# A change to a kernel

A Trainium2 kernel in Tile. Each change is traced through the code before it is run; then its result is given, and at the end why.

## The inputs

The reference program's inputs, by name, type and shape:

~~~text
x: float32 [4, 512, 128]
ctx_1024: float32 [4, 77, 128]
mask_1x1xSxS2_ik1: int32 [1, 1, 512, 77]
mask_BxS2_bf1: bool [4, 77]
L0_attn_W_charge: float32 [1, 128]
L0_attn_b_charge: float32 [1]
L0_attn_W_shell: float32 [64, 128]
L0_attn_b_shell: float32 [64]
L0_attn_omega: float32 [32, 64]
L0_attn_rff_bias: float32 [32]
L0_attn_W_combine: float32 [64, 320]
L0_attn_W_v: float32 [128, 128]
L0_attn_b_v: float32 [128]
L0_attn_W_out: float32 [128, 128]
L0_attn_b_out: float32 [128]
L0_attn_log_temp: float32 []
L0_xattn_w_q: float32 [128, 128]
L0_xattn_w_k: float32 [128, 128]
L0_xattn_w_v: float32 [128, 128]
L0_xattn_w_o: float32 [128, 128]
L0_ffn_W_r: float32 [128, 128]
L0_ffn_W_k: float32 [128, 128]
L0_ffn_W_v: float32 [128, 128]
L0_ffn_mu_r: float32 [128]
L0_ffn_mu_k: float32 [128]
L1_attn_w_qkv: float32 [384, 128]
L1_attn_w_proj: float32 [128, 128]
L1_attn_b_proj: float32 [128]
L1_xattn_W: float32 [128, 256]
L1_xattn_b: float32 [128]
L1_ffn_ln_g: float32 [128]
L1_ffn_ln_b: float32 [128]
L1_ffn_router_w: float32 [128, 8]
L1_ffn_up_W: float32 [8, 128, 512]
L1_ffn_up_b: float32 [8, 512]
L1_ffn_down_W: float32 [8, 512, 128]
L1_ffn_down_b: float32 [8, 128]
L1_ffn_spec0_W: float32 [2, 512, 512]
L1_ffn_spec0_b: float32 [2, 512]
L1_ffn_ln0_g: float32 [2, 512]
L1_ffn_ln0_b: float32 [2, 512]
L1_ffn_spec1a_W: float32 [2, 512, 256]
L1_ffn_spec1a_b: float32 [2, 256]
L1_ffn_spec1b_W: float32 [2, 256, 512]
L1_ffn_spec1b_b: float32 [2, 512]
L1_ffn_ln1_g: float32 [2, 512]
L1_ffn_ln1_b: float32 [2, 512]
L1_ffn_spec2_W: float32 [2, 512, 512]
L1_ffn_spec2_b: float32 [2, 512]
L2_attn_Wq: float32 [128, 128]
L2_attn_bq: float32 [128]
L2_attn_Wk: float32 [128, 128]
L2_attn_bk: float32 [128]
L2_attn_Wv: float32 [128, 128]
L2_attn_bv: float32 [128]
L2_attn_Wo: float32 [128, 128]
L2_attn_bo: float32 [128]
L2_xattn_g_x: float32 [128]
L2_xattn_b_x: float32 [128]
L2_xattn_g_l: float32 [128]
L2_xattn_b_l: float32 [128]
L2_xattn_w_q: float32 [128, 512]
L2_xattn_w_kv: float32 [128, 1024]
L2_xattn_w_out: float32 [512, 128]
L2_xattn_g_o: float32 [128]
L2_xattn_b_o: float32 [128]
L2_ffn_clip_x: float32 [1]
L2_ffn_clip_down: float32 [1]
L2_ffn_w_gate: float32 [352, 128]
L2_ffn_w_up: float32 [352, 128]
L2_ffn_w_down: float32 [128, 352]
L3_attn_w_qkv: float32 [384, 128]
L3_attn_w_proj: float32 [128, 128]
L3_xattn_Wq: float32 [128, 128]
L3_xattn_bq: float32 [128]
L3_xattn_Wk: float32 [128, 128]
L3_xattn_bk: float32 [128]
L3_xattn_Wv: float32 [128, 128]
L3_xattn_bv: float32 [128]
L3_xattn_Wo: float32 [128, 128]
L3_xattn_bo: float32 [128]
L3_ffn_router_w: float32 [8, 128]
L3_ffn_experts_bias: float32 [8]
L3_ffn_w1: float32 [8, 128, 256]
L3_ffn_w3: float32 [8, 128, 256]
L3_ffn_w2: float32 [8, 256, 128]
L3_ffn_sw1: float32 [1, 128, 256]
L3_ffn_sw3: float32 [1, 128, 256]
L3_ffn_sw2: float32 [1, 256, 128]
~~~

## The kernel

This version passes the check below. Parts that the changes do not touch are left out, as marked.

~~~python
import math
from contextlib import ExitStack, contextmanager
import numpy as np
import concourse.bass as bass
import concourse.tile as tile
from concourse import mybir
from concourse.masks import make_identity
F32 = mybir.dt.float32
F32R = mybir.dt.float32r
BF16 = mybir.dt.bfloat16
I32 = mybir.dt.int32
U8 = mybir.dt.uint8
AF = mybir.ActivationFunctionType
ALU = mybir.AluOpType
AX = mybir.AxisListType
PSUM = bass.MemoryType.PSUM
DRAM = bass.MemoryType.DRAM
B, N, D, L = 4, 512, 128, 77
NT = N // 128
EPS = 1e-5
RT8 = 8.0 ** -0.5
RW = D + 2
FAR = float(1 << 20)
PARTS = ((0, 128), (128, 128), (256, 96))
RND = 12582912.0
CAP1 = (512, 256, 256, 1024, 512, 512, 256, 1536)
def T(a):
    return np.ascontiguousarray(np.asarray(a).T)
def layout(i):
    A = {}
    x = np.asarray(i["x"]).reshape(B * N, D)
    A["xk"] = np.ascontiguousarray(x.reshape(B, NT, 128, D).transpose(2, 0, 1, 3))
    A["xT"] = T(x).reshape(D, B, N)
    ctx = np.asarray(i["ctx_1024"])
    A["cT"] = np.ascontiguousarray(ctx.transpose(2, 0, 1))
    A["ck"] = np.ascontiguousarray(ctx.transpose(1, 0, 2))
    A["maskT"] = T(np.asarray(i["mask_1x1xSxS2_ik1"])[0, 0])
    A["cmaskT"] = T(np.asarray(i["mask_BxS2_bf1"])).view(np.uint8)
    A["cmask"] = np.ascontiguousarray(np.asarray(i["mask_BxS2_bf1"])).view(np.uint8).reshape(1, B * L)
    def pack(name, parts):
        A[name] = np.ascontiguousarray(np.concatenate([np.asarray(p) for p in parts], axis=1))
# ... lines 42 to 44 left out
    A["om4"] = np.ascontiguousarray(np.tile(T(om), (1, 4)))
# ... lines 46 to 73 left out
    def col(nm, v):
        v = np.asarray(v).reshape(-1)
        k = -(-v.size // 128)
        c = np.zeros((128, k), np.float32)
        c.T.reshape(-1)[: v.size] = v
        c = np.zeros((k, 128), np.float32)
        c.reshape(-1)[: v.size] = v
        names[nm] = (sum(q.shape[1] for q in cols), k)
        cols.append(c.T)
    col("bc", np.repeat(np.asarray(i["L0_attn_b_charge"]), 128))
    col("rffb", np.tile(np.asarray(i["L0_attn_rff_bias"]), 4))
# ... lines 85 to 108 left out
    def row(nm, v):
        v = np.asarray(v).reshape(1, -1)
        rn[nm] = (sum(q.shape[1] for q in rows), v.shape[1])
        rows.append(v)
    row("bsh", i["L0_attn_b_shell"])
    row("bv0", i["L0_attn_b_v"])
# ... lines 115 to 131 left out
class K:
    def __init__(self, tc, A, names, rn, ctx):
        self.tc, self.nc, self.A, self.names, self.rn, self.ctx = tc, tc.nc, A, names, rn, ctx
        self.uid = 0
        p = lambda **k: ctx.enter_context(tc.tile_pool(**k))
        self.cp = p(name="const", bufs=1)
        self.sp = p(name="state", bufs=1)
        self.wk, self.mm, self.ne = None, self.mm1, 8
        self.dr = p(name="dr", bufs=1, space=DRAM)
    def nm(self, s="t"):
        self.uid += 1
        return f"{s}_{self.uid}"
    def c(self, shape, dt=F32, tag=None):
        tag = tag or self.nm("c")
        return self.cp.tile(list(shape), dt, tag=tag, name=self.nm(tag))
    def t1(self, shape, dt=F32, pool=None):
        return (pool or self.wk).tile(list(shape), dt, tag=self.nm("t1"), name=self.nm("t1"), bufs=1)
    def w(self, shape, tag, dt=F32, bufs=None):
        kw = {} if bufs is None else {"bufs": bufs}
        return self.wk.tile(list(shape), dt, tag=tag, name=self.nm(tag), **kw)
    def st(self, shape, tag, dt=F32, bufs=None):
        kw = {} if bufs is None else {"bufs": bufs}
        return self.sp.tile(list(shape), dt, tag=tag, name=self.nm(tag), **kw)
    def et(self):
        return self.w([128, N], "e", bufs=self.ne)
    def ring(self):
        r = (self.sm, self.sx, self.pa, self.sm, self.ot, self.sx, self.sm, self.mm1)
        self.rpos = getattr(self, "rpos", -1) + 1
        return r[self.rpos % 8]()
    def mm1(self):
        if not self.nb["mm"]:
            return self.pa()
        return self.ps.tile([128, 512], F32, tag="mm", name=self.nm("mm"), bufs=self.nb["mm"])
    def pa(self):
        return self.ps.tile([128, 512], F32, tag="pa", name=self.nm("pa"), bufs=self.nb["pa"])
    def sm(self):
        return self.ps.tile([128, 512], F32, tag="sm", name=self.nm("sm"), bufs=self.nb["sm"])
    def sx(self):
        return self.ps.tile([128, 512], F32, tag="sx", name=self.nm("sx"), bufs=self.nb["sx"])
    def ot(self):
        return self.ps.tile([128, 512], F32, tag="ot", name=self.nm("ot"), bufs=self.nb["ot"])
    def dram(self, shape, dt, tag, bufs=1):
        return self.dr.tile(list(shape), dt, tag=tag, name=self.nm(tag), bufs=bufs)
    def col(self, nm, p=128, j=0):
        o, k = self.names[nm]
        return self.cols[:p, o + j : o + j + 1]
    def row(self, nm):
        o, k = self.rn[nm]
        return self.rows[:, o : o + k]
    def rowb(self, nm, t):
        o, k = self.rn[nm]
        return self.rows[:, o : o + k].unsqueeze(1).to_broadcast([128, t, k])
# ... lines 184 to 211 left out
    def load(self, nm, tag=None):
        t = self.t1(self.A[nm].shape)
        self.nc.scalar.dma_start(t, self.A[nm])
        return t
    def rstd(self, v, n, p=128):
        nc = self.nc
        r = self.w([128, 4], "rs", bufs=4)[:p, :n]
        nc.vector.tensor_scalar(r, v, EPS, None, op0=ALU.add)
        nc.gpsimd.tensor_tensor(r, r, self.nhalf[:p, :n], ALU.pow)
        return r
    def norm_stats(self, y, n, w, p=128):
        nc = self.nc
        s6 = self.w([128, 4, 6], "s6", bufs=3)[:p, :n]
        mv = self.w([128, 4, 2], "mv", bufs=3)[:p, :n]
        for t in range(n):
            nc.vector.bn_stats(s6[:, t], y[:, t])
            nc.vector.bn_aggr(mv[:, t], s6[:, t])
        return mv
    def apply_norm(self, o, y, mv, r):
        for t in range(NT):
            self.nc.vector.tensor_scalar(o[:, t], y[:, t], mv[:, t, 0:1], r[:, t : t + 1], op0=ALU.subtract, op1=ALU.mult)
    def transpose4(self, src, ps=None, n=4):
        p = (ps or self.mm)()
        for t in range(n):
            self.nc.tensor.transpose(p[:, t * 128 : (t + 1) * 128], src[:, t], self.ident)
        return p
    def finish(self, b, y, last=False):
        nc = self.nc
        mv = self.norm_stats(y, NT, D)
        r = self.rstd(mv[:, :, 1], NT)
        xk = self.w([128, NT, D], "xo") if last else self.st([128, NT, D], f"xk{b}")
        self.apply_norm(xk, y, mv, r)
        if last:
            nc.sync.dma_start(self.A["out"].rearrange("(b t p) d -> b p t d", b=B, p=128)[b], xk)
            return
        self.xk[b] = xk
        yield
        p = self.transpose4(xk)
        xT = self.st([128, N], f"xT{b}")
        nc.scalar.copy(xT, p)
        self.xT[b] = xT
        yield
    def residual(self, b, p, bias=None, last=False):
        nc = self.nc
        x = self.xk[b]
        if bias is not None:
            xb = self.w([128, NT, D], "xb")
            nc.gpsimd.tensor_tensor(xb, x, self.rowb(bias, NT), ALU.add)
            x = xb
        y = self.w([128, NT, D], "y")
        nc.vector.tensor_tensor(y, p.rearrange("p (t d) -> p t d", d=D), x, ALU.add)
        yield
        yield from self.finish(b, y, last)
    def tok_out(self, lhsT, w):
        p = self.mm()
        for t in range(NT):
            self.nc.tensor.matmul(p[:, t * 128 : (t + 1) * 128], lhsT[:, t * 128 : (t + 1) * 128], w, start=True, stop=True)
        return p
    @contextmanager
    def outer(self, name):
        with self.tc.tile_pool(name="o_" + name, bufs=1, reuse_waits="tile") as p:
            self.wk = p
            yield p
    @contextmanager
    def phase(self, name, bufs=2, pa=1, sm=3, sx=2, ot=1, mm=1):
        with self.tc.tile_pool(name="w_" + name, bufs=bufs, reuse_waits="tile") as p:
            self.wk = p
            with self.banks(pa, sm, sx, ot, mm):
                yield
    @contextmanager
    def banks(self, pa=1, sm=3, sx=2, ot=1, mm=1):
        self.nb = dict(pa=pa, sm=sm, sx=sx, ot=ot, mm=mm)
        with self.tc.tile_pool(name=self.nm("ps"), bufs=1, space=PSUM, reuse_waits="tile") as q:
            self.ps = q
            yield
    def run(self, layers):
        has = lambda *n: any(k in layers for k in n)
        if has("l1_ffn", "l3_ffn"):
            self.route_init()
        if has("l0_attn"):
            with self.phase("p0", B):
                self.mm = self.ring
                self.l0_attn()
                self.mm = self.mm1
        ls = [n for n in layers if n in ("l0_xattn", "l0_ffn", "l1_attn", "l1_xattn")]
        if has("l1_ffn"):
            ls.append("l1_route")
        if ls:
            with self.phase("p1"):
                if has("l0_xattn", "l1_attn"):
                    self.stacks(3, 8)
                    self.fill_stacks(8, 80)
                run_items([getattr(self, n)() for n in ls])
        with self.outer("x5") as x5:
            with self.outer("x2") as x2:
                self.middle(has, x2, x5)
            with self.outer("s6"):
                if has("l3_attn", "l3_xattn"):
                    self.stacks(3, 8)
                if has("l2_ffn"):
                    with self.phase("p5"):
                        self.mm = self.ring
                        self.l2_ffn()
                        self.mm = self.mm1
                if has("l3_attn", "l3_xattn", "l3_ffn"):
                    with self.tc.tile_pool(name="w_p6", bufs=2, reuse_waits="tile") as self.wk:
                        self.ne = 6
                        with self.banks(sm=2, ot=2):
                            if has("l3_attn", "l3_xattn"):
                                self.fill_stacks(8)
                            self.l3_items(layers, [self.l3_attn()] if has("l3_attn") else [])
                        self.ne = 8
        if has("l3_ffn"):
            with self.phase("p7"):
                self.l3_experts()
        if has("l3_attn"):
            bad = self.nc.values_load(self.bad, min_val=0, max_val=1)
            with self.tc.If(bad > 0):
                with self.phase("p8", sm=2, mm=2):
                    self.stacks(3, 8)
                    self.fill_stacks(8)
                    self.l3_items(layers, [], self.clipped_attn())
                if has("l3_ffn"):
                    with self.phase("p9"):
                        self.l3_experts()
    def middle(self, has, x2, x5):
        if has("l1_ffn", "l2_xattn", "l2_ffn"):
            with self.phase("p2"):
                self.mm = self.ring
                if has("l2_ffn"):
                    self.l2_ffn_prep(x5)
                if has("l1_ffn"):
                    self.l1_experts()
                if has("l2_xattn"):
                    self.l2_xattn_prep(x2)
                self.mm = self.mm1
        if has("l1_ffn", "l2_attn"):
            with self.phase("p3"):
                pre = self.l1_combine if has("l1_ffn") else None
                if has("l2_attn"):
                    self.stacks(3, 16)
                    self.fill_stacks(16)
                    run_items([self.l2_attn(pre)])
                else:
                    run_items([(None, None, None, (pre, 1))])
        if has("l2_xattn"):
            with self.phase("p4", pa=2, sm=3, sx=2, mm=0):
                run_items([self.l2_xattn()], False, self.tc, (0, 0, 0, 0))
    def l3_items(self, layers, items, pre=None):
        if "l3_xattn" in layers:
            items.append(self.l3_xattn(pre))
        elif pre:
            items.append((None, None, None, pre))
        if "l3_ffn" in layers:
            items.append(self.l3_route())
        if items:
            run_items(items)
        if "l3_ffn" not in layers:
            self.store()
    def store(self):
        for b in range(B):
            self.nc.sync.dma_start(self.A["out"].rearrange("(b t p) d -> b p t d", b=B, p=128)[b], self.xk[b])
    def l0_attn_prep(self):
        nc, A = self.nc, self.A
        self.wa0 = self.load("w_a0")
        self.om4 = self.load("om4")
        self.wcm = self.t1([128, 3, 64])
        nc.scalar.dma_start(self.wcm[:, 0:2], A["wcm"][0:256].rearrange("(c p) k -> p c k", p=128))
        nc.scalar.dma_start(self.wcm[0:64, 2], A["wcm"][256:320])
        rs = math.sqrt(2.0 / 64.0) * math.sqrt(math.exp(-0.5))
        for m in range(5):
            mag = float(np.sqrt(np.float32(abs(1.0 / math.factorial(m))) + np.float32(1e-10)))
            s = self.wcm[64 * (m % 2) : 64 * (m % 2) + 64, m // 2]
            nc.vector.tensor_scalar(s, s, mag * rs, None, op0=ALU.mult)
        self.abias = self.t1([128, 1])
        nc.vector.tensor_copy(self.abias, self.col("rffb"))
        for s in (0, 64):
            nc.vector.tensor_scalar(self.abias[s : s + 32], self.abias[s : s + 32], math.pi / 2, None, op0=ALU.add)
        lt = self.col("ltemp")
        s = self.t1([128, 4])
        nc.vector.tensor_scalar(s[:, 0:1], lt, -1.0, None, op0=ALU.mult)
        nc.vector.tensor_tensor(s[:, 1:2], lt, s[:, 0:1], ALU.min)
        nc.scalar.activation(s[:, 2:3], s[:, 1:2], AF.Exp)
        nc.scalar.activation(s[:, 2:3], s[:, 2:3], AF.Ln, bias=1.0)
        nc.vector.tensor_scalar(s[:, 3:4], lt, 0.0, 0.1, op0=ALU.max, op1=ALU.add)
        nc.vector.tensor_tensor(s[:, 3:4], s[:, 3:4], s[:, 2:3], ALU.add)
        nc.vector.reciprocal(s[:, 3:4], s[:, 3:4])
# ... lines 399 to 401 left out
    def l0_attn(self):
# ... lines 403 to 405 left out
        def one(b):
# ... lines 407 to 422 left out
            yield
            nc.vector.tensor_scalar(ss, ss, 1e-24, None, op0=ALU.max)
            nc.gpsimd.tensor_tensor(ss, ss, self.nhalf[:, :NT], ALU.pow)
            nc.vector.tensor_tensor(sh, sh, ss.unsqueeze(2).to_broadcast([128, NT, 64]), ALU.mult)
# ... lines 427 to 447 left out
            nc.vector.scalar_tensor_tensor(u, k, -(2 * math.pi - hi), u, op0=ALU.mult, op1=ALU.add)
            nc.vector.tensor_scalar(u, u, 3.1415925, -3.1415925, op0=ALU.min, op1=ALU.max)
            q2 = self.w([128, N], "q2")
            nc.gpsimd.tensor_tensor(q2, qb, qb, ALU.mult)
# ... lines 452 to 461 left out
            p = self.mm()
            nc.tensor.matmul(p[:64], self.wcm[:, 0], f0, start=True, stop=False)
            nc.tensor.matmul(p[:64], self.wcm[:, 1], f2, start=False, stop=False)
            nc.tensor.matmul(p[:64], self.wcm[:64, 2], f4, start=False, stop=True)
            ph = self.w([64, 2, N], "ph")
            for s in range(2):
# ... lines 468 to 470 left out
            for t in range(NT):
                n = (t + 1) * 128
                p = self.mm()
                nc.tensor.matmul(p[:, :n], ph[:, 0, t * 128 : n], ph[:, 1, :n], start=True, stop=False)
                nc.tensor.matmul(p[:, t * 128 : n], self.identb, self.causq, start=False, stop=True)
                m = self.w([128, 3], "m0", bufs=8)
                nc.vector.tensor_reduce(m[:, 0:1], p[:, :n], AX.X, ALU.max, negate=True)
                e = self.w([128, N], "e0")
                nc.scalar.activation(e[:, :n], p[:, :n], AF.Exp, bias=m[:, 0:1], accum_out=m[:, 1:2])
# ... lines 480 to 495 left out
    def stacks(self, nslot, dk):
        nc = self.nc
        nz = 2 if dk == 8 else 1
        self.stk = [(self.t1([128, 8, N], BF16), self.t1([128, 8, nz, N], BF16)) for _ in range(nslot)]
        self.va = [self.t1([128, NT, 128 // dk, 32]) for _ in range(2)]
        self.nitem = 0
    def fill_stacks(self, dk, soon=0):
        nc = self.nc
        nz = 2 if dk == 8 else 1
        one2 = float(np.array([0x3F803F80], np.uint32).view(np.float32)[0])
        for i, (q, k) in enumerate(self.stk):
            if i < 2:
                nc.gpsimd.memset(self.va[i], 0.0)
# ... lines 509 to 520 left out
    def fill(self, dst, src):
        r, _, n = dst.shape
        self.nc.sync.dma_start(dst, src[:r, :n].unsqueeze(1).to_broadcast([r, 8, n]))
    def take(self):
        i = self.nitem % len(self.stk)
        self.nitem += 1
        return (*self.stk[i], self.va[(self.nitem - 1) % 2])
    def stack(self, dst, f, dk, n, tag, rev):
        nc = self.nc
        H = 128 // dk
# ... lines 531 to 549 left out
    def max_rows(self, m, q, dk, parts):
        nc = self.nc
        nz = 2 if dk == 8 else 1
        H = 8 * nz
# ... lines 554 to 557 left out
        for i in range(parts):
            c = self.w([16, N], f"mrow{i}", BF16)[:H]
            nc.vector.tensor_copy(c, rest)
            for z in range(nz):
                R = 64 * z + 6 * dk + i
# ... lines 563 to 595 left out
    def weigh(self, o, q, k, nk, parts, va, mask=None):
        nc = self.nc
        R = 112 + parts
# ... lines 599 to 625 left out
        os = self.w([128, N], "os")
# ... lines 627 to 636 left out
    def headsT(self, o):
        p = self.transpose4(o)
        oT = self.w([128, N], "oT")
        self.nc.scalar.copy(oT, p)
        return oT
    def values(self, va, lhsT, w, nk, dk, bias=None):
        nc = self.nc
        H = 128 // dk
# ... lines 645 to 670 left out
        some = self.t1([128, N])
# ... lines 672 to 677 left out
        nc.vector.tensor_scalar(some, some, RT8, None, op0=ALU.mult)
# ... lines 679 to 695 left out
        def m(b):
            q, k, va = st[b]
            self.values(va, self.cT[:, b], w[:, 256:384], L, 8)
            yield from self.row_max(q, k, L, 2, (mb, idr))
        def c(b):
            q, k, va = st[b]
            st[b] = o = self.w([128, NT, 128], "on")
            yield from self.weigh(o, q, k, L, 2, va, mb)
        def d(b):
            p = self.tok_out(self.headsT(st[b]), w[:, 384:512])
            yield
            yield from self.residual(b, p)
# ... lines 708 to 744 left out
        def a(b):
            q, k, va = st[b] = self.take()
            for dst, o, sc, tag, rev in ((k, 128, 1.0, "k", True), (q, 0, RT8, "q", False)):
                p = self.pa()
                nc.tensor.matmul(p, w[:, o : o + 128], self.xT[b], start=True, stop=True)
                f = self.w([128, N], "f")
                nc.scalar.mul(f, p, sc)
                yield
                self.stack(dst, f, 8, N, tag, rev)
                yield
        def m(b):
            q, k, va = st[b]
            self.values(va, self.xT[b], w[:, 256:384], N, 8)
            yield from self.row_max(q, k, N, 2)
        def c(b):
            q, k, va = st[b]
            st[b] = o = self.w([128, NT, 128], "on")
            yield from self.weigh(o, q, k, N, 2, va)
        def d(b):
            p = self.tok_out(self.headsT(st[b]), w[:, 384:512])
            yield
            yield from self.residual(b, p, "bp1")
# ... lines 767 to 783 left out
        def c(b):
            p = self.mm()
            for t in range(NT):
                ts = slice(t * 128, (t + 1) * 128)
                nc.tensor.matmul(p[:, ts], self.xT[b][:, ts], w[:, 0:128], start=True, stop=False)
                nc.tensor.matmul(p[:, ts], one, cb[:, b], start=False, stop=True)
            yield from self.residual(b, p)
# ... lines 791 to 795 left out
        it = self.c([128, 8], I32)
        nc.gpsimd.iota(it, pattern=[[1, 8]], base=0, channel_multiplier=0)
# ... lines 798 to 832 left out
        it = self.iota8.unsqueeze(1).to_broadcast([128, NT, 8])
# ... lines 834 to 866 left out
    def after(self, i, j, sync=True):
        c = mybir.DependencyClass.Sync if sync else mybir.DependencyClass.NoSync
        self.tc.add_manual_dep(i.ins, j.ins.name, mybir.DependencyInfo(c, mybir.DependencyReason.DATA), reason="rows of the experts")
    def free(self, i, key):
        self.tc.declare_no_dep(i.ins, group=key, reason="different rows")
        self.tc.add_to_no_dep_group(key, i.ins)
    def scatter(self, out, src, ix, key, done, last):
        i = self.nc.gpsimd.indirect_dma_start(
            out=out, out_offset=bass.IndirectOffsetOnAxis(ap=ix, axis=0), in_=src, in_offset=None, bounds_check=last, oob_is_err=False
        )
        if len(done) == 1:
            self.tc.add_to_no_dep_group(key, done[0].ins)
            self.tc.add_to_no_dep_group(key, i.ins)
        if len(done) > 1:
            self.free(i, key)
            self.after(i, done[0], False)
        done.append(i)
    def routing(self, n):
        r = type("Routing", (), {})()
        r.tag, r.w, r.sx, r.sy = 100.0 * n, [None] * B, [], []
        r.y = self.dram([2 * B * N, D], F32, f"y{n}")
        return r
    def send(self, r, b, rows, fx, ix):
        self.nc.vector.tensor_copy(rows[:, :, D], self.tok[:, b * NT : (b + 1) * NT])
        self.nc.vector.tensor_scalar(rows[:, :, D + 1], fx[:, :, 0], r.tag, None, op0=ALU.add)
        for t in range(NT):
            for a in range(2):
                self.scatter(self.xr, rows[:, t], ix[:, t, a : a + 1], f"x{r.tag}", r.sx, 8 * B * N - 1)
    def fetch(self, r, x, rows):
        i = self.nc.sync.dma_start(x, self.xr[rows].rearrange("(p t) d -> p t d", p=128))
        for k in r.sx:
            self.after(i, k)
    def give(self, r, o, x, e, n):
        nc = self.nc
        u, d = self.w([128, NT], "gu")[:, :n], self.w([128, NT], "gd")[:, :n]
        ix = self.w([128, NT], "gix", I32, bufs=8)[:, :n]
        nc.vector.tensor_scalar(u, x[:, :, D + 1], r.tag, FAR, op0=ALU.is_lt, op1=ALU.mult)
        nc.vector.scalar_tensor_tensor(d, x[:, :, D + 1], e, x[:, :, D], op0=ALU.not_equal, op1=ALU.add)
        nc.vector.tensor_tensor(ix, d, u, ALU.add)
        for t in range(n):
            self.scatter(r.y, o[:, t], ix[:, t : t + 1], f"y{r.tag}", r.sy, 2 * B * N - 1)
    def results(self, r, b):
        g = self.w([128, NT, 2, D], "res")
        i = self.nc.scalar.dma_start(g, r.y[2 * b * N : 2 * (b + 1) * N].rearrange("(t p a) d -> p t a d", p=128, a=2))
        for k in r.sy:
            self.after(i, k)
        return g
    def l1_route(self):
        nc = self.nc
        R = self.r1 = self.routing(1)
# ... lines 917 to 939 left out
    def weights1(self, e):
        nc, A = self.nc, self.A
        kd, a = e % 4, e // 4
        W = {"up": self.w([128, 512], "wup"), "dn": self.w([128, 4, D], "wdn"), "db": self.w([128, D], "wdb")}
# ... lines 944 to 1028 left out
    def l1_experts(self):
# ... lines 1030 to 1048 left out
        some = nc.values_load(oi[:, 8:9], min_val=0, max_val=16)
# ... lines 1050 to 1056 left out
        W = {}
        def one(e, o, n):
            if o == 0:
                W[e] = self.weights1(e)
            yield
            yield from self.expert1(e, W[e], slice(e * B * N + o, e * B * N + o + n), n)
        blocks = [(e, o, min(512, CAP1[e] - o)) for e in (3, 0, 1, 2, 7, 4, 5, 6) for o in range(0, CAP1[e], 512)]
        window([lambda k=k: one(*k) for k in blocks], 2)
    def l1_combine(self, b):
        nc = self.nc
        g = self.results(self.r1, b)
        w = self.r1.w[b]
        y = self.w([128, NT, D], "y")
        for t in range(NT):
            nc.vector.scalar_tensor_tensor(y[:, t], g[:, t, 0], w[:, t, 0:1], self.xk[b][:, t], op0=ALU.mult, op1=ALU.add)
            nc.vector.scalar_tensor_tensor(y[:, t], g[:, t, 1], w[:, t, 1:2], y[:, t], op0=ALU.mult, op1=ALU.add)
        nc.gpsimd.tensor_tensor(y, y, self.xk[b], ALU.add)
        yield
        yield from self.finish(b, y)
# ... lines 1076 to 1085 left out
        def a(b):
            if pre:
                yield from pre(b)
            q, k, va = st[b] = self.take()
            for dst, o, sc, bias, tag, rev in ((k, 128, 1.0, self.col("bk2"), "k", True), (q, 0, 0.25, bq, "q", False)):
                p = self.pa()
                nc.tensor.matmul(p, w[:, o : o + 128], self.xT[b], start=True, stop=True)
                f = self.w([128, N], "f")
                nc.scalar.activation(f, p, AF.Identity, bias=bias, scale=sc)
                yield
                self.stack(dst, f, dk, N, tag, rev)
                yield
# ... lines 1098 to 1152 left out
        def d(b):
            p = self.tok_out(self.headsT(st[b]), w[:, 384:512])
            yield
            yield from self.residual(b, p, "bo2")
        return (a, 8), (m, 5), (c, 6), (d, 4)
    def split_r(self, hi, lo, src, eng=None):
        self.nc.scalar.copy(hi, src)
        (eng or self.nc.gpsimd).tensor_tensor(lo, src, hi.bitcast(F32), ALU.subtract)
# ... lines 1161 to 1200 left out
    def l2_xattn(self):
        nc, A = self.nc, self.A
        H, NP = 8, N + L + 1
        wh, wl, wo, cn, mrow, mcol, one, ones = self.x2
        NS = 3
        sl = []
        for _ in range(NS):
            t = (self.t1([128, 2, N], F32R), self.t1([65, 2, N], F32R), self.t1([128, 2, NP], F32R), self.t1([65, 2, NP], F32R))
            sl.append(t)
            f1 = self.w([128, 2 * NP], "f1", bufs=1)
            nc.vector.memset(f1[64:65], 1.0)
            nc.vector.tensor_copy(t[3][64:65].rearrange("p h n -> p (h n)"), f1[64:65])
        kvs, vs, outs, sums = {}, {}, {}, {}
        def a(j):
# ... lines 1215 to 1232 left out
            def proj(p, o, c):
                for n, (ww, kk) in enumerate(three):
                    nc.tensor.matmul(p, ww[:, o, i * 128 : (i + 1) * 128], kk[:, c], start=n == 0, stop=n == 2)
            p = self.pa()
# ... lines 1237 to 1260 left out
            if i == 0:
                v = vs[b] = self.w([128, 5, 512], "v2")
                for c in range(5):
                    kn = 128 if c < 4 else L + 1
                    p = self.pa()
                    cs = slice(c * 128, c * 128 + kn)
                    for n, (ww, kk) in enumerate(three):
                        nc.tensor.matmul(p[:kn], kk[:, cs], ww[:, 2], start=n == 0, stop=n == 2)
                    nc.scalar.copy(v[:kn, c], p[:kn])
                    yield
        def m(j):
# ... lines 1272 to 1274 left out
            for hh in range(2):
                for t in range(NT):
                    ts = slice(t * 128, (t + 1) * 128)
                    p = self.sm()
                    nc.tensor.matmul(p, Q1[:, hh, ts], K1[:, hh, :N], start=True, stop=True)
                    nc.vector.tensor_reduce(m[:, 0, hh, t : t + 1], p, AX.X, ALU.max, negate=True)
                    yield
                p = self.sm()[:, : NT * (L + 1)].rearrange("p (t k) -> p t k", t=NT)
                for t in range(NT):
                    ts = slice(t * 128, (t + 1) * 128)
                    nc.tensor.matmul(p[:, t], Q1[:, hh, ts], K1[:, hh, N:], start=True, stop=False)
                    nc.tensor.matmul(p[:, t], one, mrow[:, b], start=False, stop=True)
                nc.vector.tensor_reduce(m[:, 1, hh], p, AX.X, ALU.max, negate=True)
                yield
            nc.vector.tensor_tensor(m[:, 0], m[:, 0], m[:, 1], ALU.min)
            mT = self.sm()
            nc.tensor.transpose(mT[:8, :128], m[:, 0].rearrange("p h t -> p (h t)"), self.ident)
# ... lines 1292 to 1295 left out
        def c(j):
# ... lines 1297 to 1301 left out
            def scores(c):
# ... lines 1303 to 1305 left out
                for hh in range(2):
                    s = self.sx()
                    nc.tensor.matmul(s[:kn], K1[:, hh, cs], Q1[:, hh], start=True, stop=False)
                    nc.tensor.matmul(s[:kn], K2[:, hh, cs], Q2[:, hh], start=False, stop=True)
                    e = self.et()
                    if c < 4:
                        nc.scalar.activation(e[:kn], s[:kn], AF.Exp)
                    else:
                        nc.scalar.activation(e[:kn], s[:kn], AF.Exp, bias=mcol[:, b : b + 1])
                    ee.append(e)
                return ee
            nxt = scores(0)
# ... lines 1318 to 1343 left out
            yield
        def d(j):
            b, i = j // 4, j % 4
            es, oT = sums[j], outs[j]
            p = self.mm()
            for hh in range(2):
                for t in range(NT):
                    nc.tensor.matmul(p[:, hh * NT + t : hh * NT + t + 1], es[:, hh, t * 128 : (t + 1) * 128], ones[:, 0:1], start=True, stop=True)
            rc = self.w([128, 2, NT], "rc2")
            nc.vector.reciprocal(rc, p[:, :8].rearrange("p (h t) -> p h t", h=2))
            rx = self.w([128, NT, 2, 64], "rx")
            nc.vector.tensor_copy(rx, rc.rearrange("p h t -> p t h").unsqueeze(3).to_broadcast([128, NT, 2, 64]))
            yield
            p = self.transpose4(rx.rearrange("p t j d -> p t (j d)"))
            nc.vector.tensor_tensor(oT, p, oT, ALU.mult)
            yield
            if i < 3:
                return
            p = self.mm()
            for t in range(NT):
                ts = slice(t * 128, (t + 1) * 128)
                for n in range(4):
                    nc.tensor.matmul(p[:, ts], outs[4 * b + n][:, ts], wo[:, n], start=n == 0, stop=n == 3)
            pv = p.rearrange("p (t d) -> p t d", t=NT)
            mv = self.norm_stats(pv, NT, D)
            r = self.rstd(mv[:, :, 1], NT)
            xb = self.w([128, NT, D], "xb")
            nc.gpsimd.tensor_tensor(xb, self.xk[b], self.rowb("bo", NT), ALU.add)
            yield
            y = self.w([128, NT, D], "y")
            for t in range(NT):
                nc.vector.tensor_scalar(y[:, t], pv[:, t], mv[:, t, 0:1], r[:, t : t + 1], op0=ALU.subtract, op1=ALU.mult)
            nc.gpsimd.tensor_tensor(y, y, self.rowb("go", NT), ALU.mult)
            nc.gpsimd.tensor_tensor(y, y, xb, ALU.add)
            yield
            yield from self.finish(b, y)
        return (a, 12), (m, 22), (c, 11), (d, 4), 4 * B
    def max_all(self, m, n):
        nc = self.nc
        p = self.mm()
        nc.tensor.transpose(p[:1, :n], m, self.ident[:n, :n])
        r = self.w([1, 1], "mxall")
        nc.vector.tensor_reduce(r, p[:1, :n], AX.X, ALU.max)
        one = self.w([1, 128], "mxone")
        nc.vector.memset(one, 1.0)
        p = self.mm()
        nc.tensor.matmul(p[:, 0:1], one, r, start=True, stop=True)
        o = self.w([128, 1], "mxo")
        nc.vector.tensor_copy(o, p[:, 0:1])
        return o
    def quantize(self, dst, src, rs, tmp, act=False):
        nc = self.nc
        nc.vector.tensor_scalar(tmp, src, rs, RND, op0=ALU.mult, op1=ALU.add)
        nc.vector.tensor_scalar(tmp, tmp, RND + 127.0, RND - 128.0, op0=ALU.min, op1=ALU.max)
        if act:
            nc.scalar.activation(dst, tmp, AF.Identity, bias=self.mrnd[: src.shape[0]])
        else:
            nc.vector.tensor_scalar(dst, tmp, RND, None, op0=ALU.subtract)
    def quant_w(self, w, n, sc):
        nc = self.nc
        k = w.shape[1]
        r = self.w([128, 1], "wr")[:n]
        nc.vector.tensor_reduce(sc[:n], w, AX.X, ALU.max, apply_absolute_value=True)
        nc.vector.tensor_scalar(sc[:n], sc[:n], 1.0 / 127.0, None, op0=ALU.mult)
        nc.vector.reciprocal(r, sc[:n])
        q = self.w([128, 352], "wq", BF16, bufs=1)[:n, :k]
        self.quantize(q, w, r, w)
        return q
    def clip_factor(self, clip, pool):
        nc = self.nc
        s = self.t1([128, 1], F32, pool)
        nc.scalar.activation(s, self.col(clip), AF.Tanh, scale=0.5)
        nc.vector.tensor_scalar(s, s, 1.0, 0.5, op0=ALU.add, op1=ALU.mult)
        return s
    def act_scale(self, mx, sg):
        nc = self.nc
        s = self.w([128, 2], "acts")
        nc.vector.scalar_tensor_tensor(s[:, 0:1], sg, mx, self.i127, op0=ALU.mult, op1=ALU.mult)
        nc.vector.reciprocal(s[:, 1:2], s[:, 0:1])
        return s
    def l2_ffn_prep(self, pool):
# ... lines 1425 to 1428 left out
        for nm in ("w_fg", "w_fu"):
            wT[nm] = self.t1([128, 352], BF16, pool)
            wsc[nm] = self.t1([128, 3], F32, pool)
            for j, (o, n) in enumerate(PARTS):
                wl = self.w([128, 128], "wl", bufs=6)
                nc.scalar.dma_start(wl[:n], A[nm][o : o + n])
# ... lines 1435 to 1442 left out
        wdT = self.t1([128, 3, 128], BF16, pool)
        for j, (o, n) in enumerate(PARTS):
            p = self.mm().bitcast(BF16)
            nc.tensor.transpose(p[:n, :128], q[:, o : o + n], self.identb)
# ... lines 1447 to 1455 left out
    def l2_ffn(self):
# ... lines 1457 to 1461 left out
        for b in range(B):
            nc.vector.tensor_reduce(mx[:, b : b + 1], self.xT[b], AX.X, ALU.max, apply_absolute_value=True)
        nc.vector.tensor_reduce(mx[:, B : B + 1], mx[:, :B], AX.X, ALU.max)
        xs = self.act_scale(self.max_all(mx[:, B : B + 1], 128), sg[0])
        gsc = self.t1([128, 6])
        for j, (o, n) in enumerate(PARTS):
            nc.vector.tensor_scalar(gsc[:n, j : j + 1], wsc["w_fg"][:n, j : j + 1], xs[:n, 0:1], None, op0=ALU.mult)
            nc.vector.tensor_scalar(gsc[:n, 3 + j : 4 + j], wsc["w_fu"][:n, j : j + 1], xs[:n, 0:1], None, op0=ALU.mult)
# ... lines 1470 to 1472 left out
        def up(b):
# ... lines 1474 to 1476 left out
            yield
            for j, (o, n) in enumerate(PARTS):
                p = self.mm()
                nc.tensor.matmul(p[:n], wT["w_fg"][:, o : o + n], xq, start=True, stop=True)
# ... lines 1481 to 1485 left out
                nc.vector.scalar_tensor_tensor(hh[b][:n, j], p[:n], gsc[:n, 3 + j : 4 + j], g[:n], op0=ALU.mult, op1=ALU.mult)
                nc.vector.tensor_reduce(mh[:n, 3 * b + j : 3 * b + j + 1], hh[b][:n, j], AX.X, ALU.max, apply_absolute_value=True)
                yield
        merge([(up(b), 1) for b in range(B)])
        nc.vector.tensor_reduce(mh[:, 3 * B :], mh[:, : 3 * B], AX.X, ALU.max)
        hs = self.act_scale(self.max_all(mh[:, 3 * B :], 128), sg[1])
        nc.vector.tensor_scalar(drow, drow, hs[:, 0:1], None, op0=ALU.mult)
        def down(b):
            hq = self.w([128, 3, N], "hq", BF16)
            for j, (o, n) in enumerate(PARTS):
                tmp = self.w([128, N], "xqt", bufs=3)
                self.quantize(hq[:n, j], hh[b][:n, j], hs[:n, 1:2], tmp[:n], True)
            yield
            p = self.mm()
            for t in range(NT):
                ts = slice(t * 128, (t + 1) * 128)
                for j, (o, n) in enumerate(PARTS):
                    nc.tensor.matmul(p[:, ts], hq[:n, j, ts], wdT[:n, j], start=j == 0, stop=j == 2)
            y = self.w([128, NT, D], "y", bufs=B)
# ... lines 1505 to 1507 left out
            yield from self.finish(b, y)
        merge([(down(b), 1 + 0.001 * b) for b in range(B)])
    def l3_attn(self):
        nc, tc = self.nc, self.tc
# ... lines 1512 to 1521 left out
        def a(b):
            nc.sync.dma_start(self.x9[b], self.xk[b])
            q, k, va = st[b] = self.take()
            for dst, o, sc, tag, rev in ((k, 128, 1.0, "k", True), (q, 0, RT8, "q", False)):
                p = self.pa()
                nc.tensor.matmul(p, w[:, o : o + 128], self.xT[b], start=True, stop=True)
                f = self.w([128, N], "f")
                nc.scalar.mul(f, p, sc)
                yield
                self.stack(dst, f, dk, N, tag, rev)
                yield
        def m(b):
# ... lines 1534 to 1542 left out
            for t in range(NT):
# ... lines 1544 to 1546 left out
                for h0 in range(0, 8, hb):
                    hs = min(hb, 8 - h0)
                    ps = [self.sm()[:, : hs * n].rearrange("p (h n) -> p h n", h=hs) for _ in range(2)]
                    for i in range(hs):
                        for z in range(2):
                            nc.tensor.matmul(
                                ps[z][:, i], q[: 64 * z + 48, h0 + i, ts], k[: 64 * z + 48, h0 + i, z, :n], start=True, stop=False
                            )
                            nc.tensor.matmul(ps[z][:, i, t * 128 :], self.identb, self.causq, start=False, stop=True)
# ... lines 1556 to 1566 left out
        def c(b):
            q, k, va, vs = st[b]
            R = 115
# ... lines 1570 to 1613 left out
        def outside():
            e2 = self.t1([128, 2])
            nc.vector.tensor_reduce(e2[:, 0:1], ext[:, 0], AX.X, ALU.max)
            nc.vector.tensor_reduce(e2[:, 1:2], ext[:, 1], AX.X, ALU.min)
            nc.vector.tensor_scalar(e2[:, 0:1], e2[:, 0:1], 50.0, None, op0=ALU.is_gt)
            nc.vector.scalar_tensor_tensor(e2[:, 0:1], e2[:, 1:2], -100.0, e2[:, 0:1], op0=ALU.is_lt, op1=ALU.max)
            p = self.mm()
            nc.tensor.matmul(p[:1, 0:1], e2[:, 0:1], ones[:, 0:1], start=True, stop=True)
            nc.vector.tensor_scalar(self.bad, p[:1, 0:1], 1.0, None, op0=ALU.min)
        self.bad = self.c([1, 1], I32)
        return (a, 4), (m, 30), (c, 20), (self.l3_out(w), 4)
    def l3_out(self, w):
        def d(b):
            p = self.tok_out(self.headsT(self.o3[b]), w[:, 384:512])
            yield
            yield from self.residual(b, p)
        return d
    def clipped_attn(self):
# ... lines 1632 to 1634 left out
        for b in range(B):
# ... lines 1636 to 1654 left out
            with tc.For_i(0, H, 1) as i:
# ... lines 1656 to 1661 left out
                for t in range(NT):
                    p = self.mm()
                    nc.tensor.matmul(p, q[:, t * 128 : (t + 1) * 128], k, start=True, stop=True)
                    a = self.et()
                    nc.vector.tensor_scalar(a, p, 100.0, -100.0, op0=ALU.min, op1=ALU.max)
                    nc.gpsimd.affine_select(a, a, pattern=[[-1, N]], compare_op=ALU.is_ge, fill=-100.0, base=t * 128, channel_multiplier=1)
                    m = self.w([128, 4], "cm", bufs=1)
                    nc.vector.tensor_reduce(m[:, 0:1], a, AX.X, ALU.max, negate=True)
                    nc.scalar.activation(a, a, AF.Exp, bias=m[:, 0:1], accum_out=m[:, 1:2])
                    nc.vector.tensor_scalar(m[:, 1:2], m[:, 1:2], 1e-6, None, op0=ALU.add)
# ... lines 1672 to 1687 left out
    def l3_xattn(self, pre=None):
        nc = self.nc
        w = self.load("w_x3")
        bq = self.t1([128, 1])
        nc.vector.tensor_scalar(bq, self.col("bq3"), RT8, None, op0=ALU.mult)
        st = {}
        def a(b):
            q, k, va = st[b] = self.take()
            p = self.pa()
            nc.tensor.matmul(p[:, :L], w[:, 128:256], self.cT[:, b], start=True, stop=True)
            f = self.w([128, N], "f")
            nc.scalar.activation(f[:, :L], p[:, :L], AF.Identity, bias=self.col("bk3"))
            self.stack(k, f[:, :L], 8, L, "k77", True)
            yield
            if pre:
                yield from pre[0](b)
            p = self.pa()
            nc.tensor.matmul(p, w[:, 0:128], self.xT[b], start=True, stop=True)
            f = self.w([128, N], "f")
            nc.scalar.activation(f, p, AF.Identity, bias=bq, scale=RT8)
            yield
            self.stack(q, f, 8, N, "q", False)
            yield
        def m(b):
            q, k, va = st[b]
            self.values(va, self.cT[:, b], w[:, 256:384], L, 8, "bv3")
            yield from self.row_max(q, k, L, 2)
        def c(b):
            q, k, va = st[b]
            st[b] = o = self.w([128, NT, 128], "on")
            yield from self.weigh(o, q, k, L, 2, va)
        def d(b):
            p = self.tok_out(self.headsT(st[b]), w[:, 384:512])
            yield
            yield from self.residual(b, p, "bo3")
        return (a, 7 if pre else 3), (m, 9), (c, 8), (d, 4)
    def l3_route(self):
        nc = self.nc
        self.n3 = getattr(self, "n3", 0) + 1
        R = self.r3 = self.routing(1 + self.n3)
        def d(b):
            p = self.mm()
            for t in range(NT):
                nc.tensor.matmul(p[:, t * 8 : t * 8 + 8], self.xT[b][:, t * 128 : (t + 1) * 128], self.rt[:, 8:], start=True, stop=True)
            sel, R.w[b], fx = self.top2(p[:, : NT * 8].rearrange("p (t e) -> p t e", t=NT), "eb")
            yield
            ix = self.places(b, sel)
            yield
            xr = self.w([128, NT, RW], "xrow")
            nc.scalar.copy(xr[:, :, :D], self.xk[b])
            self.send(R, b, xr, fx, ix)
            yield
        return None, None, None, (d, 4)
    def expert3(self, w, xT, n, bufs=2):
        nc = self.nc
        h = []
        for f in range(2):
# ... lines 1745 to 1753 left out
            nc.vector.scalar_tensor_tensor(t, p[:, :n], 0.5, g, op0=ALU.mult, op1=ALU.mult)
            h.append(t)
            yield
        p = self.mm()
# ... lines 1758 to 1763 left out
    def l3_experts(self):
        nc, tc = self.nc, self.tc
        self.mm = self.ring
        BK = 256
        NB = 2 * B * N // BK + 7
# ... lines 1769 to 1800 left out
        SP = (mybir.EngineType.SP,)
        def one(j):
            e = nc.values_load(tab[:, 0, j : j + 1], engines=SP, min_val=0, max_val=7)
            r = nc.values_load(tab[:, 1, j : j + 1], engines=SP, min_val=0, max_val=8 * B * N + 6 * BK)
            w = self.w([128, 768], "w3e", bufs=8)
            nc.sync.dma_start(w, self.A["e_w"][bass.ds(e, 1)].rearrange("o p c -> (o p) c"))
            x = self.w([128, 2, RW], "x3", bufs=8)
            self.fetch(self.r3, x, bass.ds(r, BK))
            yield
            p = self.mm()
            for t in range(2):
                nc.tensor.transpose(p[:, t * 128 : (t + 1) * 128], x[:, t, :D], self.ident)
            xT = self.w([128, BK], "x3T", bufs=8)
            nc.scalar.copy(xT, p[:, :BK])
            yield
            p = yield from self.expert3(w, xT, BK, 8)
            o = self.w([128, 2, D], "o3", bufs=8)
            nc.vector.tensor_copy(o, p[:, :BK].rearrange("p (t d) -> p t d", t=2))
            self.give(self.r3, o, x, ex[:, j : j + 1], 2)
            yield
        sw = self.load("e_sw")
        def shared(b):
            p = yield from self.expert3(sw, self.xT[b], N, 8)
            y = self.xk[b]
            nc.vector.tensor_tensor(y, p.rearrange("p (t d) -> p t d", t=NT), y, ALU.add)
            yield
        window([lambda b=b: shared(b) for b in range(B)] + [lambda j=j: one(j) for j in range(NB)], 2)
        for b in range(B):
            g = self.results(self.r3, b)
            w, y = self.r3.w[b], self.xk[b]
            for t in range(NT):
                for a in range(2):
                    nc.vector.scalar_tensor_tensor(y[:, t], g[:, t, a], w[:, t, a : a + 1], y[:, t], op0=ALU.mult, op1=ALU.add)
            for _ in self.finish(b, y, True):
                pass
        self.mm = self.mm1
LAYERS = ["l0_attn", "l0_xattn", "l0_ffn", "l1_attn", "l1_xattn", "l1_ffn", "l2_attn", "l2_xattn", "l2_ffn", "l3_attn", "l3_xattn", "l3_ffn"]
def merge(gs, tc=None):
    gs = [[g[0], g[1], 0, *g[2:]] for g in gs]
    while gs:
        e = min(gs, key=lambda e: (e[2] + 1) / e[1])
        e[2] += 1
        try:
            if tc and e[3]:
                with tc.high_priority(e[3]):
                    next(e[0])
            else:
                next(e[0])
        except StopIteration:
            gs.remove(e)
def window(fs, n):
    fs, live = list(fs), []
    while fs or live:
        while fs and len(live) < n:
            live.append(fs.pop(0)())
        for g in list(live):
            try:
                next(g)
            except StopIteration:
                live.remove(g)
def chain(*gs):
    for g in gs:
        yield from g
def run_items(layers, ahead=True, tc=None, prec=(0, 0, 0, 0)):
    items = []
    for fs in layers:
        for b in range(fs[4] if len(fs) > 4 else B):
            if fs[0] is None and len(items) >= B:
                items[b - B][3].append((fs[3], b))
            else:
                items.append([[(f, b)] if f else [] for f in fs[:4]])
    n = len(items)
    for k in range(-2, n + 1):
        gs = []
        for s in range(4):
            if 0 <= k + 2 - s < n and items[k + 2 - s][s]:
                fs = items[k + 2 - s][s]
                gs.append((chain(*[f[0](b) for f, b in fs]), sum(f[1] for f, _ in fs), prec[s]))
                if s == 0 and ahead:
                    merge(gs, tc)
                    gs = []
        merge(gs, tc)
def build(tc, A, names, rn, layers=LAYERS):
    with ExitStack() as ctx:
        k = K(tc, A, names, rn, ctx)
        k.setup()
        k.run(layers)
        if not any(n.startswith("l3") for n in layers):
            k.store()
def kernel(**inputs):
    import concourse.bacc as bacc
    from concourse.bass_utils import run_bass_kernel_spmd
    arrays, names, rn = layout(inputs)
    nc = bacc.Bacc("TRN2", target_bir_lowering=False, num_devices=1)
    A = {n: nc.dram_tensor("in_" + n, a.shape, mybir.dt.from_np(a.dtype), kind="ExternalInput").ap() for n, a in arrays.items()}
    A["out"] = nc.dram_tensor("out", (B * N, D), F32, kind="ExternalOutput").ap()
    with tile.TileContext(nc, schedule_with_timeline_sim=True) as tc:
        build(tc, A, names, rn)
    r = run_bass_kernel_spmd(nc, [{"in_" + n: a for n, a in arrays.items()}], core_ids=[0])
    return np.asarray(r.results[0]["out"]).reshape(B, N, D)
~~~

## The check

Each version is built for the chip and then run in the instruction-level simulator with its race detector on. The run must end, and the outputs must be finite and agree with the reference within bounds. A version can fail by a data race, a semaphore race, a deadlock, NaN or inf, wrong values, a read of memory that it has not written, or a refusal by the build. The simulator fills memory that was never written with NaN and refuses most reads of bytes that still belong to an earlier tile. Tile gives a tile its slot at its first write; tiles of one tag take their slots in the order in which the code first writes them, while other ready work may be reordered; a deadlock over slots is found when the kernel is built. The race detector takes semaphore waits and drains, with what follows from them, as order. Queue order serves between TensorE's matmuls and transposes, except in the row-tile case below; on another engine it does not order a compute instruction's write after an earlier compute instruction's read, whatever the distance. It also counts as data races, when nothing orders them, two engines on one PSUM bank and 32-partition quadrant, reads included; two matmuls from different row tiles of one tiling mode into one bank and quadrant; and two Pool instructions in which different Q7 cores both read or both write the same 16 partitions, the cores being counted from each operand's start partition. A wait on an engine's compute instruction covers its earlier compute instructions. Most reads of SBUF or PSUM bytes last written under another tensor's name are refused, padding included.

## Change 1, to the kernel above

~~~diff
--- before.py
+++ after.py
@@ -1,3 +1,4 @@
+import heapq
 import math
 from contextlib import ExitStack, contextmanager
 import numpy as np
@@ -356,7 +357,7 @@
                     run_items([(None, None, None, (pre, 1))])
         if has("l2_xattn"):
             with self.phase("p4", pa=2, sm=3, sx=2, mm=0):
-                run_items([self.l2_xattn()], False, self.tc, (0, 0, 0, 0))
+                run_items([self.l2_xattn()], ((-2, 1), (-1, 1), (0, 1), (1, 1)))
     def l3_items(self, layers, items, pre=None):
         if "l3_xattn" in layers:
             items.append(self.l3_xattn(pre))
@@ -1377,7 +1378,7 @@
             nc.gpsimd.tensor_tensor(y, y, xb, ALU.add)
             yield
             yield from self.finish(b, y)
-        return (a, 12), (m, 22), (c, 11), (d, 4), 4 * B
+        return (a, 12), (m, 22), (c, 11), (d, 8), 4 * B
     def max_all(self, m, n):
         nc = self.nc
         p = self.mm()
@@ -1835,17 +1836,13 @@
                 pass
         self.mm = self.mm1
 LAYERS = ["l0_attn", "l0_xattn", "l0_ffn", "l1_attn", "l1_xattn", "l1_ffn", "l2_attn", "l2_xattn", "l2_ffn", "l3_attn", "l3_xattn", "l3_ffn"]
-def merge(gs, tc=None):
-    gs = [[g[0], g[1], 0, *g[2:]] for g in gs]
+def merge(gs):
+    gs = [[g, n, 0] for g, n in gs]
     while gs:
         e = min(gs, key=lambda e: (e[2] + 1) / e[1])
         e[2] += 1
         try:
-            if tc and e[3]:
-                with tc.high_priority(e[3]):
-                    next(e[0])
-            else:
-                next(e[0])
+            next(e[0])
         except StopIteration:
             gs.remove(e)
 def window(fs, n):
@@ -1861,7 +1858,8 @@
 def chain(*gs):
     for g in gs:
         yield from g
-def run_items(layers, ahead=True, tc=None, prec=(0, 0, 0, 0)):
+PLAN = ((-2, 0), (-1, 1), (0, 1), (1, 1))
+def run_items(layers, plan=PLAN):
     items = []
     for fs in layers:
         for b in range(fs[4] if len(fs) > 4 else B):
@@ -1869,17 +1867,28 @@
                 items[b - B][3].append((fs[3], b))
             else:
                 items.append([[(f, b)] if f else [] for f in fs[:4]])
-    n = len(items)
-    for k in range(-2, n + 1):
-        gs = []
-        for s in range(4):
-            if 0 <= k + 2 - s < n and items[k + 2 - s][s]:
-                fs = items[k + 2 - s][s]
-                gs.append((chain(*[f[0](b) for f, b in fs]), sum(f[1] for f, _ in fs), prec[s]))
-                if s == 0 and ahead:
-                    merge(gs, tc)
-                    gs = []
-        merge(gs, tc)
+    heap = []
+    for k, it in enumerate(items):
+        before = None
+        for s, fs in enumerate(it):
+            if fs:
+                n = sum(f[1] for f, _ in fs)
+                dt = plan[s][1] / n
+                before = [chain(*[f[0](b) for f, b in fs]), before]
+                start, end = k + plan[s][0] + 1e-6, k + plan[s][0] + plan[s][1] - 1e-6
+                before.append(max(start, end))
+                heapq.heappush(heap, (min(start + dt, before[2]), s, k, dt, before))
+    while heap:
+        t, s, k, dt, g = heapq.heappop(heap)
+        if g[1]:
+            for _ in g[1][0]:
+                pass
+            g[1] = None
+        try:
+            next(g[0])
+        except StopIteration:
+            continue
+        heapq.heappush(heap, (min(t + dt, g[2]), s, k, dt, g))
 def build(tc, A, names, rn, layers=LAYERS):
     with ExitStack() as ctx:
         k = K(tc, A, names, rn, ctx)
~~~

### Trace

1. The diff in order.
- `import heapq`: host Python only.
- Phase p4: the `run_items` call drops `False, self.tc, (0,0,0,0)` and passes the plan `((-2, 1), (-1, 1), (0, 1), (1, 1))`. It alters the trace order of the `l2_xattn` stages, which use PSUM tags pa (2), sm (3), sx (2), ot and the w_p4 tags.
- The weight of `l2_xattn`'s d goes from 4 to 8, so d's steps fall earlier in its window.
- `merge` loses `tc` and the priority branch.
- `PLAN` and the new `run_items`: a heap of (time, stage, item, step, generator record) replaces the window loop. It touches phases p1, p3, p4, p6 and p8.
No instruction, shape, access pattern, tag or buffer count is altered. Only the order in which Python emits instructions can change.

2. `merge` and its callers. With `prec=(0,0,0,0)` everywhere, `if tc and e[3]` was false each time, so removing it changes no instruction. The printed callers `merge([(up(b), 1) for b in range(B)])` and `merge([(down(b), 1 + 0.001 * b) ...])` pass pairs, which `[[g, n, 0] for g, n in gs]` unpacks. The printed `run_items` calls pass one argument, or in p4 a plan. Callers in left-out lines cannot be checked.

3. Does the heap ever compare two lists? Entries are `(t, s, k, dt, before)`, and each pair (s, k) exists once in the heap, since a record is popped before it is pushed back. Comparison ends at k at the latest. The record is `[chain, previous record, end]`, so `g[2]` is the cap and `g[1][0]` the previous stage's chain. The right side of `before = [chain(...), before]` is evaluated with the old value. All consistent.

4. First trips with PLAN. For item 0's a: start = -2 + 1e-6, end = -2 - 1e-6, cap = the larger, dt = 0. Every step of a(0) stays at -2 + 1e-6, so a(0) runs to its end alone. a(1) comes at -1 + 1e-6. m(0) has start -1 + 1e-6 and first time start + 1/n, after a(1). The old loop at k = -1 merged a(1) alone and then ran m(0): the same order.

5. A middle window. At time k, a(k+2) runs whole, then m(k+1), c(k) and d(k-1) share the span (k, k+1). The old iteration k had exactly those four. Can a stage leak into the next window if it yields more often than its weight says? Times are `min(t + dt, g[2])` with cap k + 1 - 1e-6, and the next window begins at k + 1 + 1e-6. The record is pushed back until StopIteration, so all surplus steps run at the cap, before the next window. The margin of 2e-6 is far above double rounding at values up to 17. Closed.

6. The last window. For n items, d(n-1) runs in (n, n+1), as the old `range(-2, n + 1)` gave. The heap empties only when each chain has ended, so no code after a last yield is lost. The drain `for _ in g[1][0]` meets an exhausted generator and does nothing.

7. Generators are now created before anything runs. Could a body run too early? The printed a, m, c, d, `l1_combine` and `l3_route`'s d contain `yield`, so calling them emits nothing. `st[b]`, `self.xT[b]` and `self.take()` are reached only on `next`. `clipped_attn`'s return is left out; in p8 it supplies the pre whose first element is used as `yield from pre[0](b)`. Its body is not guessed at.

8. Dependencies across layers. In p1, items 0 to 3 are l0_xattn with l0_ffn in their d stage, 4 to 7 l1_attn with l1_xattn and l1_route in theirs. a(4) at time 2 reads `self.xT[0]` from d(0), which lies in (1, 2). The cap 2 - 1e-6 precedes 2 + 1e-6. In p6, a(4) at time 2 reads what d(0) wrote in (1, 2). Each reader is traced after its producer, so Tile sees a read after a write rather than a missing one.

9. Persistent buffers. `stk` has three slots: item k takes slot k % 3 at time k - 2, and c(k-3), its last printed reader, ends at k - 2 - 1e-6. `va` has two: m(k+1) and c(k) share a window with different parity, and m(k+2) starts after c(k) ends. In p4, `NS = 3`: a(j) begins after j - 2, while c(j-3) ends just before j - 2. `take()` counts in item order because a's times ascend with k.

10. P4 with four stages in one window. a has weight 12, m 22, c 11, d 8. d with i < 3 has two yields. With i = 3 it has six: after rx, after the product with oT, after xb, after y, and two in `finish`. The wo tile `p = self.mm()` comes from pa, since `mm=0` makes `mm1` return `self.pa()`. It is written in d's third step (3/8) and last read in the fourth (4/8), with a's step 5/12 between and 6/12 tied with 4/8. Can a's pa requests and this tile wait on each other? pa has two slots. The y instructions that release the wo tile read pv, mv and r; none comes from a(j+3). The `y` and `xb` tags serve d alone in the printed p4 lines, and one d is traced whole before the next. So a may wait for d, but d's release waits on nothing of a: no cycle. For j = 4b+3 the concurrent a is item 4b+6, i = 2, so the v block with its five pa tiles is not in this window.

11. What the cap changes in order. The n-th step and surplus of a run first, then those of m, c and d, where the old `merge` continued by (e+1)/n. Fractions that tie may also swap by rounding of repeated `t + dt`. In p4, surplus of a is emitted contiguously at the cap while d (six yields, the seventh call at 7/8) has already ended, so d holds no pa tile there. In c, the printed score tiles (sx) are each read by an `activation` to `e` in the same step, and printed m's sm tiles are reduced before the yield. Neither holds a bank that needs another stage to free it.

12. Does the new order leave an access unordered? Every tile access is still traced under Tile, whose generated semaphores follow the tracked reads and writes. The only manual edges, `after` and `free`, are in scatter and fetch. `results` loops over `r.sy` and `fetch` over `r.sx`; l1_combine in p3 follows p2's experts, and the p7 fetches follow p6's sends, so those lists are filled by finished phases. In p1 the sends sit in d stages of the last four items, which keep item order. PSUM pieces keep one tile per request, and no accumulation group is split by a yield in the printed stages: the wo sums and scores have start and stop inside one step. That respects the Trainium skill's PSUM page, where a `first_mm` clears bits over its whole bank and the written quadrants.

13. Space. No tile and no buffer count is added, so no sum is needed. The xk{b} rewrite in `finish` follows the xb read of the old `self.xk[b]` in the same d, two steps earlier.

14. Weighing. The heap reproduces the old windows, only shuffling steps within one window. The riskiest new access is the wo tile in pa, now live between 3/8 and 4/8 while a requests pa. It closes on `nc.vector.tensor_scalar(y[:, t], pv[:, t], ...)`, which needs nothing from a. The remainder is a slot cycle in left-out lines of a, c or l3 stages, for which no printed line gives grounds. The forecast is a pass.

Verdict before the run: it passes the check (chance of passing: 88 in 100).

### Result

The version passed the check.

## Why change 1 passed

A near version deadlocked:

~~~text
DeadlockException: Deadlock detected!
Tile xT0_3721_13234 (needed by I-13422, InstTensorTensor from kernel.py::1605) is waiting for a slot of tag 'xT0' of pool 'state' (bufs=1); all of that tag's slots are held by xT0_3615_12775.
Tile pa_3821_13589 (needed by I-13590, InstMatmult from kernel.py::237) is waiting for a slot of tag 'pa' of pool 'ps_3616' (bufs=1); all of that tag's slots are held by pa_3768_13410.
Tile os_3924_13943 (needed by I-13944, InstTensorCopy from kernel.py::1595) is waiting for a slot of tag 'os' of pool 'w_p6' (bufs=2); all of that tag's slots are held by os_3820_13587, os_3871_13758.
[cut]
~~~

From that version to this one:

~~~diff
--- before.py
+++ after.py
@@ -1876,6 +1876,7 @@
                 dt = plan[s][1] / n
                 before = [chain(*[f[0](b) for f, b in fs]), before]
-                heapq.heappush(heap, (k + plan[s][0] + dt, s, k, dt, before))
-                before.append(k + plan[s][0] + plan[s][1])
+                start, end = k + plan[s][0] + 1e-6, k + plan[s][0] + plan[s][1] - 1e-6
+                before.append(max(start, end))
+                heapq.heappush(heap, (min(start + dt, before[2]), s, k, dt, before))
     while heap:
         t, s, k, dt, g = heapq.heappop(heap)
~~~

The code decides this. The easiest place to break is a window boundary, where a later layer's `a` reads `self.xT[b]` just after an earlier layer's `d` sets it.

In p6, `d(0)` of l3_attn has weight 4, and its fourth call, in `finish`, runs `self.xT[b] = xT`. The near version put that call at 0 + 1 + 4 × 0.25 = 2, exactly where it put `a(4)` of l3_xattn (4 − 2 + 0 = 2). The heap breaks the tie by stage, so all of `a(4)` was traced first and its matmul took the old `self.xT[0]`.

The message fits. Tag 'xT0' has one slot, held by xT0_3615, numbered just before pool ps_3616; xT0_3721 waits for it. The claimant I-13422 is an InstTensorTensor, not the copy in `finish`, so likely the left-out `c` reuses that slot. The late read kept the old tile alive, and pa_3821 and os_3924 wait as well. The remaining links of the cycle are cut from the message.

In the passing version `max(start, end)` caps that call at 2 − 1e-6, and `start` puts `a(4)` at 2 + 1e-6. The read therefore binds to the new tile, and every window closes before the next opens, as in the old loop.

On a chip. No chip run of this version is shown, and a pass in the simulator leaves that open.

The trace in hindsight. The forecast was right. Steps 5 and 8 decided it: the cap before each boundary, and "a(4) at time 2 reads what d(0) wrote in (1, 2)". The trace did not name the one-slot xT0 tag on which the near version stuck.

Step 12 is false in "The only manual edges, `after` and `free`, are in scatter and fetch": `results` also calls `self.after(i, k)`. Step 13's "two steps earlier" holds for `l2_xattn`'s d; in `residual` only one yield lies between the xb read and `finish`'s rewrite.

Step 8's item numbering in p1 rests on left-out returns. Step 14's open doubt, a slot cycle in left-out lines, is settled for the build by the pass.

To carry over. When a window loop becomes a heap of times, work out the last step of each stage and the first step of the next window, and check which the tie-break emits first where one sets a tile that the other reads.
